# A change to a kernel

A Trainium2 kernel in Tile for eight cores. Each change is traced through the code before it is run; then its result is given, and at the end why.

## The inputs

From the reference program:

~~~python
kernel_name = 'mk_seq_postln_d1_jaxref_r4_7eecaf'
~~~

The reference program's inputs, by name, type and shape, before any split over the cores:

~~~text
L0_attn_x: bfloat16 [16, 512, 256]
L0_attn_qkv_w: bfloat16 [256, 768]
L0_attn_qkv_b: bfloat16 [768]
L0_attn_rq_w: bfloat16 [256, 64]
L0_attn_rq_b: bfloat16 [64]
L0_attn_rkv_w: bfloat16 [256, 128]
L0_attn_rkv_b: bfloat16 [128]
L0_attn_rout_w: bfloat16 [64, 256]
L0_attn_rout_b: bfloat16 [256]
L0_attn_out_w: bfloat16 [256, 256]
L0_attn_out_b: bfloat16 [256]
L0_attn_gl_w: bfloat16 [16, 1]
L0_attn_gr_w: bfloat16 [16, 1]
L0_ffn_w_up: bfloat16 [1024, 256]
L0_ffn_w_down: bfloat16 [256, 1024]
~~~

## The kernel

This version passes the check below. Parts that the changes do not touch are left out, as marked.

~~~python
import numpy as np
import ml_dtypes
from concourse import bass, mybir
from concourse.libnrt import ArmIdentity, get_dma_mask_from_physical
from concourse.kernels.custom_comms.operand import DstId, remote_transfer
BF = mybir.dt.bfloat16
F32 = mybir.dt.float32
ACTF = mybir.ActivationFunctionType
OP = mybir.AluOpType
AX = mybir.AxisListType
ENG = mybir.EngineType
FORCE = False
PIECES = [(0, 0, 256), (0, 256, 256)] + [(1, 128 * m, 128) for m in range(4)]
def input_shard_spec():
    return {"L0_attn_x": (("core_a", "core_b", "hbm"), None, None)}
def _consts():
    bf = ml_dtypes.bfloat16
    p = np.arange(128)
    a = p[:, None]
    r = p[None, :]
    c = {}
    c["ident"] = np.eye(128)
    c["pool"] = (a // 8 == np.arange(16)[None, :])
    c["own"] = a < r
    prev = (a >= r) & ~((a == 0) & (r == 0))
    c["prev"] = prev
    c["blk"] = (a // 16 == r // 16)
    tok = np.arange(512)[None, :]
    c["lm"] = ((a % 64) < tok // 8)
    NEG = -1e30
    first = np.concatenate([np.zeros((128, 128), bool), (a < r).T], axis=1)
    rest = np.concatenate([prev.T, (a < r).T], axis=1)
    c["rm"] = np.where(np.concatenate([first, rest, rest, rest], axis=1), 0.0, NEG)
    lr = [np.tile(np.arange(64)[None, :] < (128 * n + a) // 8, (1, 2)) for n in range(4)]
    c["lrm"] = np.where(np.concatenate(lr, axis=1), 0.0, NEG)
    off, arrs, o = {}, [], 0
    for k, v in c.items():
        off[k] = (o, o + v.shape[1])
        o += v.shape[1]
        arrs.append(v.astype(np.float32))
    bfarr = np.concatenate(arrs, axis=1).astype(bf)
    km = (a // 16 == np.arange(8)[None, :]).astype(np.float32)
    sm = np.zeros((128, 4, 20), np.float32)
    sm[0, 0, :16] = 1
    sm[:8, 0, 16:] = 1
    sm = sm.reshape(128, 80)
    misc = np.zeros((128, 8), np.float32)
    misc[:, 0] = -0.5
    misc[:, 1] = 0.5
    misc[:, 2] = 1e-5
    misc[:, 3] = -16.0
    fparr = np.concatenate([km, sm, 1.0 - sm, misc, np.ones((128, 128))], axis=1).astype(np.float32)
    return bfarr, off, fparr
# ... lines 54 to 60 left out
def _arrivals(arm):
# ... lines 62 to 66 left out
    return n
def _bcast(ap, n, pos):
    l = [list(e) for e in ap.ap]
    l.insert(pos, [0, n])
    return bass.AP(ap.tensor, ap.offset, l)
def kernel(tc, ins, outs):
# ... lines 73 to 78 left out
    V, S, G, T = nc.vector, nc.scalar, nc.gpsimd, nc.tensor
    from contextlib import ExitStack
    with ExitStack() as es:
        cpool = es.enter_context(tc.sbuf_pool(name="cst", bufs=1))
        wk = es.enter_context(tc.sbuf_pool(name="wk", bufs=2))
        psS = es.enter_context(tc.psum_pool(name="psS", bufs=2))
        psA = es.enter_context(tc.psum_pool(name="psA", bufs=1))
        psG = es.enter_context(tc.psum_pool(name="psG", bufs=3))
        dpool = es.enter_context(tc.tile_pool(name="land", bufs=1, space=bass.MemoryType.DRAM))
        land = [dpool.tile([8, PIECES[i][2], 256], BF, name=f"ld{i}") for i in range(6)]
        ov = out.rearrange("(r b) s d -> b r s d", b=2)
        def ct(shape, dt, name):
            return cpool.tile(shape, dt, name=name)
# ... lines 92 to 103 left out
        def W(k, v):
            return cb[:, off[k][0]:off[k][1]]
# ... lines 106 to 114 left out
        S.activation(out=wrm[:, 0:1], in_=zz[:, 0:1], func=ACTF.Exp)
        wps = psA.tile([128, 512], F32, name="wps", tag="A")
# ... lines 117 to 141 left out
        ident = W("ident", 0)
# ... lines 143 to 149 left out
        misc = cf[:, 168:176]
        ones_f = cf[:, 176:304]
        xT = [ct([128, 2, 512], BF, f"xT{b}") for b in range(2)]
# ... lines 153 to 160 left out
        rvb = ct([128, 2, 2, 34], BF, "rvb")
        dens = ct([128, 8, 20], F32, "dens")
        lo = ct([128, 8, 384], BF, "lo")
        lT = [ct([128, 3, 512], BF, f"lT{b}") for b in range(2)]
        uT = [ct([128, 2, 512], BF, f"uT{b}") for b in range(2)]
        bc = ct([128, 8], F32, "bc")
        for t in range(2):
            V.tensor_copy(out=kmk[0][t][:, :, 0:128], in_=_bcast(zz[:, 0:128], 8, 1))
        V.tensor_copy(out=kmk[1][0][:], in_=_bcast(zz[:], 8, 1))
        G.memset(rvb[:], 0.0)
        for jj in range(2):
# ... lines 172 to 184 left out
        def kmk_dma(b, t, q):
            for j in range(8):
                q[j % len(q)].dma_start(out=kmk[b][t][16 * j:16 * j + 16, j, 128:640], in_=kT[b][16 * j:16 * j + 16, t, :])
        def f_x(b):
            for k in range(2):
                px = psG.tile([128, 512], BF, name="px", tag="G")
# ... lines 191 to 193 left out
        def f_bias():
            pb = psG.tile([128, 8], BF, name="pbc", tag="G")
            T.transpose(pb[:], brow[:], ident[0:8, 0:8])
            V.tensor_copy(out=bc[:, 0:6], in_=pb[:, 0:6])
        def f_k(b, t, eng):
            pk = psG.tile([128, 512], F32, name="pk", tag="G")
# ... lines 200 to 207 left out
        def f_q(b, t):
            pq = psG.tile([128, 512], F32, name="pq", tag="G")
# ... lines 210 to 218 left out
        def f_v(b, ms):
            for m in ms:
                pv = psG.tile([128, 256], F32, name="pv", tag="G")
# ... lines 222 to 225 left out
        def f_pool(b):
            pp = psG.tile([128, 2, 64], F32, name="pp", tag="G")
# ... lines 228 to 231 left out
        def f_rq(b):
            pr = psG.tile([128, 512], F32, name="pr", tag="G")
# ... lines 234 to 236 left out
        def f_rk(b):
            prk = psG.tile([128, 128], F32, name="prk", tag="G")
# ... lines 239 to 251 left out
        def lat_scores(b):
            pls = []
            for p in range(2):
                pz = psG.tile([128, 512], F32, name="pz", tag="G")
                T.matmul(pz[:], lhsT=rkb[:, b, p, :], rhs=rqT[:, b, :], start=True, stop=True)
                pl = wk.tile([128, 512], BF, name=f"pl{p}")
                S.activation(out=pl[:], in_=pz[:], func=ACTF.Exp, scale=0.25)
                V.tensor_tensor(out=pl[:], in0=pl[:], in1=lm, op=OP.mult)
                pls.append(pl)
            return pls
        def scores(b, n, t, prev):
            ps = psS.tile([128, 1024], F32, name="ps", tag="S")
            c = 128 * n + (0 if prev else 128)
            for j in range(8):
                T.matmul(ps[:, 128 * j:128 * j + 128], lhsT=kmk[b][t][:, j, c:c + 128], rhs=qT[b][:, t, 128 * n:128 * n + 128], start=True, stop=True)
            pt = wk.tile([128, 1024], BF, name="pt", bufs=6)
            S.activation(out=pt[:], in_=ps[:], func=ACTF.Exp, bias=misc[:, 3:4], scale=0.25)
            pm = pt[:].rearrange("p (h r) -> p h r", h=8)
            if not prev and t == 1 and n in (0, 2, 3):
                G.affine_select(out=pm, in_=pm, pattern=[[0, 8], [1, 128]], base=-1, channel_multiplier=-1, compare_op=OP.is_ge, fill=0.0)
            elif prev:
                G.affine_select(out=pm, in_=pm, pattern=[[0, 8], [-128, 128]], base=-1, channel_multiplier=129, compare_op=OP.is_ge, fill=0.0)
            else:
                V.tensor_tensor(out=pm, in0=pm, in1=_bcast(own_m, 8, 1), op=OP.mult)
            return pt
        def av(b, n, t, tiles, pa):
# ... lines 278 to 283 left out
        def finish_block(b, n, pls, pa):
            for p in range(2):
                T.matmul(pa[:, 272 + 34 * p:306 + 34 * p], lhsT=pls[p][:, 128 * n:128 * n + 128], rhs=rvb[:, b, p, :], start=True, stop=True)
            hp = tc.high_priority(400)
            hp.__enter__()
            pav = pa[:, 0:340].rearrange("p (h e) -> p h e", e=17)
            dn = dens[:, 4 * b + n, :]
            V.tensor_tensor(out=dn, in0=pav[:, :, 16], in1=smask[:, n, :], op=OP.add)
            rc = wk.tile([128, 20], F32, name="rc")
            V.reciprocal(out=rc[:], in_=dn)
            V.tensor_tensor(out=lo[:, 4 * b + n, 0:320].rearrange("p (h e) -> p h e", e=16), in0=pav[:, :, 0:16], in1=_bcast(rc[:], 16, 2), op=OP.mult)
            hp.__exit__(None, None, None)
        pls = {}
        pend = []
        pas = {}
        def flush():
            b, n, t, tiles = pend.pop(0)
            if t == 0:
                pas[b, n] = psA.tile([128, 512], F32, name="pa", tag="A")
            av(b, n, t, tiles, pas[b, n])
            if t == 1:
                finish_block(b, n, pls[b], pas[b, n])
        def step(b, n, t, fl=1):
            tiles = [scores(b, n, t, False)]
            if n > 0:
                tiles.append(scores(b, n, t, True))
            pend.append((b, n, t, tiles))
            for _ in range(fl):
                flush()
        def flag(bs):
            w = 80 * len(bs)
            d = dens[:, 4 * bs[0]:4 * bs[0] + 4 * len(bs), :].rearrange("p m h -> p (m h)")
            hp = tc.high_priority(400)
            hp.__enter__()
            c1 = wk.tile([128, 160], BF, name="c1")
            V.tensor_scalar(out=c1[:, 0:w], in0=d, scalar1=1e-30, scalar2=None, op0=OP.is_ge)
            c2 = wk.tile([128, 160], BF, name="c2")
            V.scalar_tensor_tensor(out=c2[:, 0:w], in0=d, scalar=1e30, in1=c1[:, 0:w], op0=OP.is_le, op1=OP.mult)
            hp.__exit__(None, None, None)
            return c2, w
        def load_flag(c2, w):
            pf = psG.tile([1, 160], F32, name="pf", tag="G")
            T.matmul(pf[:, 0:w], lhsT=ones_b[:], rhs=c2[:, 0:w], start=True, stop=True)
            fi = wk.tile([1, 1], mybir.dt.int32, name="fi")
            with nc.allow_low_precision("exact count"):
                V.tensor_reduce(out=fi[:], in_=pf[:, 0:w], axis=AX.X, op=OP.add)
            return fi, 128 * w
        def safe_attention(b):
            rm = W("rm", 0).rearrange("p (n c) -> p n c", n=4)
            lrm = W("lrm", 0).rearrange("p (n c) -> p n c", n=4)
            with tc.For_i(0, 4, 1) as n:
                q0 = bass.ds(n * 128, 128)
                pa = psG.tile([128, 512], F32, name="spa", tag="G")
                for u in range(10):
                    lat = u >= 8
                    t, jp = u // 4, u % 4
                    w = 64 if lat else 256
                    ps = psG.tile([128, 2, w], F32, name="sps", tag="G")
                    if lat:
                        T.matmul(ps[:].rearrange("p a c -> p (a c)"), lhsT=rqT[:, b, q0], rhs=rkb[:, b, u - 8, :], start=True, stop=True)
                        madd = lrm[:, bass.ds(n, 1), :].rearrange("p o (a c) -> p (o a) c", a=2)
                    else:
                        for i in range(2):
                            T.matmul(ps[:, i, :], lhsT=qT[b][:, t, q0], rhs=kmk[b][t][:, 2 * jp + i, bass.ds(n * 128, 256)], start=True, stop=True)
                        madd = _bcast(rm[:, bass.ds(n, 1), :].rearrange("p o c -> p (o c)"), 2, 1)
                    sm = wk.tile([128, 2, w], F32, name=f"sm{w}", bufs=1)
                    V.scalar_tensor_tensor(out=sm[:], in0=ps[:], scalar=0.25, in1=madd, op0=OP.mult, op1=OP.add)
                    mx = wk.tile([128, 2], F32, name="mx", bufs=1)
                    V.tensor_reduce(out=mx[:], in_=sm[:], axis=AX.X, op=OP.max)
                    V.tensor_scalar(out=mx[:], in0=mx[:], scalar1=-1.0, scalar2=None, op0=OP.mult)
                    sp = wk.tile([128, 2, w], BF, name=f"sp{w}", bufs=1)
                    for i in range(2):
                        S.activation(out=sp[:, i, :], in_=sm[:, i, :], func=ACTF.Exp, bias=mx[:, i:i + 1], scale=1.0)
                    nt = w // 64
                    pt = psG.tile([128, 4, 128], BF, name="spt", tag="G")
                    flat = sp[:].rearrange("p a c -> p (a c)")
                    nt = w * 2 // 128
                    for i in range(nt):
                        T.transpose(pt[:, i, :], flat[:, 128 * i:128 * i + 128], ident)
                    st = wk.tile([128, 4, 128], BF, name="sst", bufs=1)
                    V.tensor_copy(out=st[:, 0:nt, :], in_=pt[:, 0:nt, :])
                    if lat:
                        p = u - 8
                        T.matmul(pa[:, 272 + 34 * p:306 + 34 * p], lhsT=st[:, 0, :], rhs=rvb[:, b, p, :], start=True, stop=True)
                    else:
                        for i in range(2):
                            h = 8 * t + 2 * jp + i
                            for k in range(2):
                                T.matmul(pa[:, 17 * h:17 * h + 17], lhsT=st[:, 2 * i + k, :],
                                         rhs=vF[b][:, bass.ds(n + k, 1), 17 * h:17 * h + 17].rearrange("p o e -> p (o e)"), start=k == 0, stop=k == 1)
                pav = pa[:, 0:340].rearrange("p (h e) -> p h e", e=17)
                rc = wk.tile([128, 20], F32, name="src", bufs=1)
                V.reciprocal(out=rc[:], in_=pav[:, :, 16])
                V.tensor_tensor(out=rc[:], in0=rc[:], in1=nsmask[:, bass.ds(n, 1), :].rearrange("p o h -> p (o h)"), op=OP.mult)
                V.tensor_tensor(out=lo[:, bass.ds(n + 4 * b, 1), 0:320].rearrange("p o (h e) -> p (o h) e", e=16), in0=pav[:, :, 0:16], in1=_bcast(rc[:], 16, 2), op=OP.mult)
        def guard(bs, flagged, after=ACTF.Exp):
            fi, full = flagged
            r = nc.values_load(fi[0:1, 0:1], min_val=0, max_val=full)
            with tc.If(r < (1000000 if FORCE else full), preferred_fallthrough_block=False):
                for b in bs:
                    safe_attention(b)
                if after != ACTF.Exp:
                    S.activation(out=wrm[:, 1:2], in_=zz[:, 0:1], func=after)
        glb = ct([128, 128], BF, "glb")
        grb = ct([128, 128], BF, "grb")
        rwT = ct([128, 2, 128], BF, "rwT")
        RG = ct([128, 256], BF, "RG")
        RW = ct([128, 256], BF, "RW")
        nwr = ct([128, 256], BF, "nwr")
        woh = ct([128, 2, 256], BF, "woh")
        ones_b = ct([128, 1], BF, "onesb")
        V.memset(ones_b[:], 1.0)
        def gate_weights():
            pt_ = psG.tile([128, 260], BF, name="prt", tag="G")
# ... lines 398 to 407 left out
            pg = psG.tile([128, 512], F32, name="pg", tag="G")
# ... lines 409 to 415 left out
        wuT = ct([128, 2, 1024], BF, "wuT")
        wdT = ct([128, 8, 256], BF, "wdT")
        def ternary(src, which):
            sc = wk.tile([128, 2048], BF, name=f"sc{which}", bufs=1)
            ab = wk.tile([128, 1], F32, name="ab")
            S.activation(out=sc[:], in_=src[:], func=ACTF.Abs, accum_out=ab[:])
            yield
            pb = psG.tile([128, 1], F32, name="pb", tag="G")
            T.matmul(pb[:], lhsT=ones_f, rhs=ab[:], start=True, stop=True)
            th = wk.tile([128, 2], F32, name="th")
            V.tensor_scalar(out=th[:, 0:1], in0=pb[:], scalar1=0.5 / 262144.0, scalar2=None, op0=OP.mult)
            V.tensor_scalar(out=th[:, 1:2], in0=pb[:], scalar1=-0.5 / 262144.0, scalar2=None, op0=OP.mult)
            ng = wk.tile([128, 2048], BF, name=f"ng{which}", bufs=1)
# ... lines 429 to 435 left out
            for hf in range(2):
                pw = psG.tile([128, 1024], BF, name="pw", tag="G")
# ... lines 438 to 441 left out
                else:
                    for f4 in range(4):
                        ft = 4 * hf + f4
                        for dt in range(2):
                            T.transpose(pw[:, 256 * f4 + 128 * dt:256 * f4 + 128 * dt + 128], ng[:, 1024 * dt + 128 * ft:1024 * dt + 128 * ft + 128], ident)
                    V.tensor_copy(out=wdT[:, 4 * hf:4 * hf + 4, :], in_=pw[:].rearrange("p (f d) -> p f d", f=4))
                yield
        xn = ct([128, 2, 4, 256], BF, "xn")
        xnT = [[ct([128, 2, 256], BF, f"xnT{b}{mp}") for mp in range(2)] for b in range(2)]
        t1s = ct([128, 8], F32, "t1s")
        e2s = ct([128, 8], F32, "e2s")
        def gate(b):
            for n in range(4):
                ptr = psG.tile([128, 384], BF, name="ptr", tag="G")
                for t in range(3):
                    T.transpose(ptr[:, 128 * t:128 * t + 128], lo[:, 4 * b + n, 128 * t:128 * t + 128], ident)
                V.tensor_copy(out=lT[b][:, :, 128 * n:128 * n + 128], in_=ptr[:].rearrange("p (t c) -> p t c", t=3))
                if n % 2:
                    yield
            for t in range(2):
                pz = psG.tile([128, 512], F32, name="pgz", tag="G")
                T.matmul(pz[:], lhsT=glb[:], rhs=lT[b][:, t, :], start=True, stop=False)
                T.matmul(pz[:], lhsT=RG[:, 128 * t:128 * t + 128], rhs=lT[b][:, 2, :], start=False, stop=True)
                th = wk.tile([128, 512], BF, name="gth")
                S.activation(out=th[:], in_=pz[:], func=ACTF.Tanh, scale=0.5)
                pr = psG.tile([128, 512], F32, name="pgr", tag="G")
                T.matmul(pr[:], lhsT=ident, rhs=lT[b][:, t, :], start=True, stop=False)
                T.matmul(pr[:], lhsT=nwr[:, 128 * t:128 * t + 128], rhs=lT[b][:, 2, :], start=False, stop=True)
                V.scalar_tensor_tensor(out=uT[b][:, t, :], in0=th[:], scalar=1.0, in1=pr[:], op0=OP.add, op1=OP.mult)
                yield
        def ln1(b, mp):
            hp = tc.high_priority(300)
            hp.__enter__()
            po = psG.tile([128, 2, 256], F32, name="po", tag="G")
            mv = wk.tile([128, 2, 2], F32, name="mv")
            c = slice(4 * b + 2 * mp, 4 * b + 2 * mp + 2)
            for i in range(2):
                m = 2 * mp + i
                sl = slice(128 * m, 128 * m + 128)
                for t in range(2):
                    T.matmul(po[:, i, :], lhsT=uT[b][:, t, sl], rhs=woh[:, t, :], start=t == 0, stop=False)
                T.matmul(po[:, i, :], lhsT=lT[b][:, 2, sl], rhs=RW[:], start=False, stop=False)
                for k in range(2):
                    T.matmul(po[:, i, 128 * k:128 * k + 128], lhsT=xT[b][:, k, sl], rhs=ident, start=False, stop=k == 1)
            for i in range(2):
                st = wk.tile([128, 6], F32, name="st")
                V.bn_stats(out=st[:], in_=po[:, i, :])
                V.bn_aggr(out=mv[:, i, :], in_=st[:])
            vv = wk.tile([128, 2, 2], F32, name="vv")
            V.tensor_tensor(out=vv[:], in0=_bcast(mv[:, :, 1], 2, 2), in1=_bcast(misc[:, 2:6:3], 2, 1), op=OP.add)
            rs = wk.tile([128, 2, 2], F32, name="rs")
            G.tensor_tensor(out=rs[:], in0=vv[:], in1=_bcast(misc[:, 0:2], 2, 1), op=OP.pow)
            t1 = t1s[:, c]
            V.tensor_tensor(out=t1, in0=rs[:, :, 0], in1=rs[:, :, 1], op=OP.mult)
            V.tensor_scalar(out=t1, in0=t1, scalar1=1e-8, scalar2=None, op0=OP.add)
            V.reciprocal(out=t1, in_=t1)
            s2 = wk.tile([128, 2], F32, name="s2")
            V.tensor_tensor(out=s2[:], in0=rs[:, :, 0], in1=t1, op=OP.mult)
            nb = wk.tile([128, 2], F32, name="nb")
            V.scalar_tensor_tensor(out=nb[:, 0:1], in0=mv[:, 0, 0:1], scalar=-1.0, in1=s2[:, 0:1], op0=OP.mult, op1=OP.mult)
            V.scalar_tensor_tensor(out=e2s[:, c], in0=t1, scalar=1e-5, in1=t1, op0=OP.mult, op1=OP.mult)
            if b == 0:
                V.tensor_scalar(out=xn[:, b, 2 * mp, :], in0=po[:, 0, :], scalar1=mv[:, 0, 0:1], scalar2=s2[:, 0:1], op0=OP.subtract, op1=OP.mult)
            else:
                S.activation(out=xn[:, b, 2 * mp, :], in_=po[:, 0, :], func=ACTF.Identity, bias=nb[:, 0:1], scale=s2[:, 0:1])
            V.tensor_scalar(out=xn[:, b, 2 * mp + 1, :], in0=po[:, 1, :], scalar1=mv[:, 1, 0:1], scalar2=s2[:, 1:2], op0=OP.subtract, op1=OP.mult)
            hp.__exit__(None, None, None)
            yield
        def xnorm_t(b, mp):
            xnp = psG.tile([128, 2, 2, 128], BF, name="xnp", tag="G")
            for i in range(2):
                for k in range(2):
                    T.transpose(xnp[:, k, i, :], xn[:, b, 2 * mp + i, 128 * k:128 * k + 128], ident)
            V.tensor_copy(out=xnT[b][mp][:].rearrange("p k (i c) -> p k i c", i=2), in_=xnp[:])
            yield
        hT = [[[ct([128, 4, 256], BF, f"hT{b}{mp}{q}") for q in range(2)] for mp in range(2)] for b in range(2)]
        h2 = [[[ct([128, 4, 256], BF, f"h2{b}{mp}{q}") for q in range(2)] for mp in range(2)] for b in range(2)]
        om = [ct([128, PIECES[i][2] // 128, 256], BF, f"om{i}") for i in range(6)]
        def up(b, mp):
            for q in range(2):
                ph = psS.tile([128, 4, 256], F32, name="ph", tag="S")
                for i in range(4):
                    ft = 4 * q + i
                    for k in range(2):
                        T.matmul(ph[:, i, :], lhsT=wuT[:, k, 128 * ft:128 * ft + 128], rhs=xnT[b][mp][:, k, :], start=k == 0, stop=k == 1)
                hh = hT[b][mp][q]
                S.activation(out=hh[:], in_=ph[:], func=ACTF.Gelu)
                eng = G if b == 0 and q == 0 else V
                eng.tensor_tensor(out=h2[b][mp][q][:], in0=hh[:], in1=hh[:], op=OP.mult)
                yield
        def down(b, mp):
            c = slice(4 * b + 2 * mp, 4 * b + 2 * mp + 2)
            pss = psG.tile([128, 2], F32, name="pss", tag="G")
            pds = psS.tile([128, 2, 512], F32, name="pds", tag="S")
            ri = wk.tile([128, 2], F32, name="ri")
            mv = wk.tile([128, 2, 2], F32, name="mw")
            y = wk.tile([128, 2, 256], F32, name="y")
            rs = wk.tile([128, 2], F32, name="rt")
            for mm in range(2):
                for ft in range(8):
                    T.matmul(pss[:, mm:mm + 1], lhsT=h2[b][mp][ft // 4][:, ft % 4, 128 * mm:128 * mm + 128], rhs=ones_b[:], start=ft == 0, stop=ft == 7)
            for i in range(2):
                sl = slice(128 * i, 128 * i + 128)
                for ft in range(8):
                    T.matmul(pds[:, i, 0:256], lhsT=hT[b][mp][ft // 4][:, ft % 4, sl], rhs=wdT[:, ft, :], start=ft == 0, stop=ft == 7)
            yield
            if b == 0:
                V.tensor_scalar(out=ri[:], in0=pss[:], scalar1=1.0 / 1024.0, scalar2=None, op0=OP.mult)
                G.tensor_tensor(out=ri[:], in0=ri[:], in1=_bcast(misc[:, 1], 2, 1), op=OP.pow)
            else:
                S.activation(out=ri[:], in_=pss[:], func=ACTF.Sqrt, scale=1.0 / 1024.0)
            V.tensor_scalar(out=ri[:], in0=ri[:], scalar1=1e-8, scalar2=None, op0=OP.add)
            V.reciprocal(out=ri[:], in_=ri[:])
            V.tensor_tensor(out=ri[:], in0=ri[:], in1=t1s[:, c], op=OP.mult)
            yield
            for i in range(2):
                m = 2 * mp + i
                V.scalar_tensor_tensor(out=y[:, i, :], in0=pds[:, i, 0:256], scalar=ri[:, i:i + 1], in1=xn[:, b, m, :], op0=OP.mult, op1=OP.add)
                st = wk.tile([128, 6], F32, name="su")
                V.bn_stats(out=st[:], in_=y[:, i, :])
                V.bn_aggr(out=mv[:, i, :], in_=st[:])
                if b == 1:
                    S.activation(out=rs[:, i:i + 1], in_=mv[:, i, 1:2], func=ACTF.Sqrt, bias=e2s[:, 4 * b + m:4 * b + m + 1], scale=1.0)
                    V.reciprocal(out=rs[:, i:i + 1], in_=rs[:, i:i + 1])
                    V.tensor_scalar(out=om[2 + m][:, 0, :], in0=y[:, i, :], scalar1=mv[:, i, 0:1], scalar2=rs[:, i:i + 1], op0=OP.subtract, op1=OP.mult)
            if b == 0:
                vv = wk.tile([128, 2], F32, name="vw")
                V.tensor_tensor(out=vv[:], in0=mv[:, :, 1], in1=e2s[:, c], op=OP.add)
                G.tensor_tensor(out=rs[:], in0=vv[:], in1=_bcast(misc[:, 0], 2, 1), op=OP.pow)
                for i in range(2):
                    V.tensor_scalar(out=om[mp][:, i, :], in0=y[:, i, :], scalar1=mv[:, i, 0:1], scalar2=rs[:, i:i + 1], op0=OP.subtract, op1=OP.mult)
            yield
        def send(cc, ids):
            for arm in tc.SwitchCoreId([ENG.Pool, ENG.SP], n=128):
                me = arm.logical % 8
                if me == 0:
                    if ids[0] == 0:
                        cc.wait_entry_barrier(synchronizes=[l[:] for l in land])
                    for i in ids:
                        cc.wait_inc(cc.sems[i], _arrivals(arm), acquire=[land[i][:]])
                    for i in ids:
                        b, o, w = PIECES[i]
                        nc.sync.dma_start(out=ov[b, 0, o:o + w, :].rearrange("(m p) d -> p m d", p=128), in_=om[i][:])
                        nc.sync.dma_start(out=ov[b, 1:8, o:o + w, :], in_=land[i][1:8])
                else:
                    tgt = _target(arm)
                    mask = get_dma_mask_from_physical(int(arm), int(tgt))
                    for i in ids:
                        cc.remote_dma_fused([remote_transfer(
                            dst_ids=[DstId(tgt.pa.rid, tgt.pa.pnc)], dma_engine_mask=mask,
                            remote_sem=cc.sems[i].sem, src=om[i][:],
                            dst=land[i][me].rearrange("(m p) d -> p m d", p=128))])
        def run(g, k=1000):
            for _ in range(k):
                if next(g, 0) == 0:
                    return
        def chain(*gs):
            for g in gs:
                yield from g
        def gap(k):
            for _ in range(k):
                yield
        def weave(main, fill, k):
            while next(main, 0) != 0:
                run(fill, k)
            run(fill)
        es.enter_context(tc.manual_schedule(engines={ENG.PE, ENG.Activation}))
        t0, t1_ = ternary(wun, 0), ternary(wdn, 1)
# ... lines 610 to 628 left out
        pls[0] = lat_scores(0)
# ... lines 630 to 647 left out
        step(1, 0, 0)
        run(t1_, 1)
        step(1, 0, 1)
        pls[1] = lat_scores(1)
        run(gw)
        run(t1_, 1)
        f0 = load_flag(*flag([0]))
        step(1, 1, 0)
        run(t0)
        guard([0], f0)
        step(1, 1, 1)
        g0 = gate(0)
        run(g0, 2)
        step(1, 2, 0)
        run(g0, 1)
        step(1, 2, 1)
        run(g0)
        step(1, 3, 0)
        run(ln1(0, 0))
        step(1, 3, 1)
        run(ln1(0, 1))
        run(t1_)
        flush()
        run(xnorm_t(0, 0))
        u = up(0, 0)
        run(u, 1)
        flush()
        f1 = flag([1])
        with tc.collective(replica_groups=[list(range(8))], shared_outs=[l[:] for l in land], sems=6) as cc:
            run(xnorm_t(0, 1))
            f1 = load_flag(*f1)
            run(u)
            guard([1], f1, ACTF.Gelu)
            g1 = gate(1)
            run(g1, 2)
            u = up(0, 1)
            run(u, 1)
            run(g1, 1)
            run(u)
            run(g1)
            d0, d1 = down(0, 0), down(0, 1)
            run(d0, 1)
            run(ln1(1, 0))
            run(ln1(1, 1))
            run(d1, 1)
            run(d0)
            send(cc, [0])
            run(d1)
            send(cc, [1])
            for mp in range(2):
                run(xnorm_t(1, mp))
                run(up(1, mp))
            d0, d1 = down(1, 0), down(1, 1)
            run(d0, 1)
            run(d1, 1)
            run(d0)
            run(d1)
            send(cc, [2, 3, 4, 5])
~~~

## The check

Each version is built for the chip and then run in the instruction-level simulator with its race detector on. The run must end, and the outputs must be finite and agree with the reference within bounds. A version can fail by a data race, a semaphore race, a deadlock, NaN or inf, wrong values, a read of memory that it has not written, or a refusal by the build. The simulator fills memory that was never written with NaN and refuses most reads of bytes that still belong to an earlier tile. Tile gives a tile its slot at its first write; tiles of one tag take their slots in the order in which the code first writes them, while other ready work may be reordered; a deadlock over slots is found when the kernel is built.

## Change 1, to the kernel above

~~~diff
--- before.py
+++ after.py
@@ -10,7 +10,7 @@
 AX = mybir.AxisListType
 ENG = mybir.EngineType
 FORCE = False
-PIECES = [(0, 0, 256), (0, 256, 256)] + [(1, 128 * m, 128) for m in range(4)]
+PIECES = [(0, 0, 256), (0, 256, 256), (1, 0, 256), (1, 256, 128), (1, 384, 128)]
 def input_shard_spec():
     return {"L0_attn_x": (("core_a", "core_b", "hbm"), None, None)}
 def _consts():
@@ -85,7 +85,7 @@
         psA = es.enter_context(tc.psum_pool(name="psA", bufs=1))
         psG = es.enter_context(tc.psum_pool(name="psG", bufs=3))
         dpool = es.enter_context(tc.tile_pool(name="land", bufs=1, space=bass.MemoryType.DRAM))
-        land = [dpool.tile([8, PIECES[i][2], 256], BF, name=f"ld{i}") for i in range(6)]
+        land = [dpool.tile([8, PIECES[i][2], 256], BF, name=f"ld{i}") for i in range(len(PIECES))]
         ov = out.rearrange("(r b) s d -> b r s d", b=2)
         def ct(shape, dt, name):
             return cpool.tile(shape, dt, name=name)
@@ -161,8 +161,8 @@
         rvb = ct([128, 2, 2, 34], BF, "rvb")
         dens = ct([128, 8, 20], F32, "dens")
         lo = ct([128, 8, 384], BF, "lo")
-        lT = [ct([128, 3, 512], BF, f"lT{b}") for b in range(2)]
-        uT = [ct([128, 2, 512], BF, f"uT{b}") for b in range(2)]
+        lT = [[ct([128, 3, 256], BF, f"lT{b}{h}") for h in range(2)] for b in range(2)]
+        uT = [[ct([128, 2, 256], BF, f"uT{b}{h}") for h in range(2)] for b in range(2)]
         bc = ct([128, 8], F32, "bc")
         for t in range(2):
             V.tensor_copy(out=kmk[0][t][:, :, 0:128], in_=_bcast(zz[:, 0:128], 8, 1))
@@ -267,7 +267,7 @@
             pt = wk.tile([128, 1024], BF, name="pt", bufs=6)
             S.activation(out=pt[:], in_=ps[:], func=ACTF.Exp, bias=misc[:, 3:4], scale=0.25)
             pm = pt[:].rearrange("p (h r) -> p h r", h=8)
-            if not prev and t == 1 and n in (0, 2, 3):
+            if not prev and t == 1 and (n in (0, 2) or n == 3 and b == 0):
                 G.affine_select(out=pm, in_=pm, pattern=[[0, 8], [1, 128]], base=-1, channel_multiplier=-1, compare_op=OP.is_ge, fill=0.0)
             elif prev:
                 G.affine_select(out=pm, in_=pm, pattern=[[0, 8], [-128, 128]], base=-1, channel_multiplier=129, compare_op=OP.is_ge, fill=0.0)
@@ -289,11 +289,13 @@
             pav = pa[:, 0:340].rearrange("p (h e) -> p h e", e=17)
             dn = dens[:, 4 * b + n, :]
             V.tensor_tensor(out=dn, in0=pav[:, :, 16], in1=smask[:, n, :], op=OP.add)
+            if n == 3 or (n == 1 and b == 1):
+                flags[b, n] = flag(b, 0 if b == 0 else n - 1, n + 1)
             rc = wk.tile([128, 20], F32, name="rc")
             V.reciprocal(out=rc[:], in_=dn)
             V.tensor_tensor(out=lo[:, 4 * b + n, 0:320].rearrange("p (h e) -> p h e", e=16), in0=pav[:, :, 0:16], in1=_bcast(rc[:], 16, 2), op=OP.mult)
             hp.__exit__(None, None, None)
-        pls = {}
+        pls, flags = {}, {}
         pend = []
         pas = {}
         def flush():
@@ -310,28 +312,25 @@
             pend.append((b, n, t, tiles))
             for _ in range(fl):
                 flush()
-        def flag(bs):
-            w = 80 * len(bs)
-            d = dens[:, 4 * bs[0]:4 * bs[0] + 4 * len(bs), :].rearrange("p m h -> p (m h)")
-            hp = tc.high_priority(400)
-            hp.__enter__()
-            c1 = wk.tile([128, 160], BF, name="c1")
+        def flag(b, n0, n1):
+            w = 20 * (n1 - n0)
+            d = dens[:, 4 * b + n0:4 * b + n1, :].rearrange("p m h -> p (m h)")
+            c1 = wk.tile([128, 80], BF, name="c1")
             V.tensor_scalar(out=c1[:, 0:w], in0=d, scalar1=1e-30, scalar2=None, op0=OP.is_ge)
-            c2 = wk.tile([128, 160], BF, name="c2")
+            c2 = wk.tile([128, 80], BF, name="c2")
             V.scalar_tensor_tensor(out=c2[:, 0:w], in0=d, scalar=1e30, in1=c1[:, 0:w], op0=OP.is_le, op1=OP.mult)
-            hp.__exit__(None, None, None)
             return c2, w
         def load_flag(c2, w):
-            pf = psG.tile([1, 160], F32, name="pf", tag="G")
+            pf = psG.tile([1, 80], F32, name="pf", tag="G")
             T.matmul(pf[:, 0:w], lhsT=ones_b[:], rhs=c2[:, 0:w], start=True, stop=True)
             fi = wk.tile([1, 1], mybir.dt.int32, name="fi")
             with nc.allow_low_precision("exact count"):
                 V.tensor_reduce(out=fi[:], in_=pf[:, 0:w], axis=AX.X, op=OP.add)
             return fi, 128 * w
-        def safe_attention(b):
+        def safe_attention(b, n0, n1):
             rm = W("rm", 0).rearrange("p (n c) -> p n c", n=4)
             lrm = W("lrm", 0).rearrange("p (n c) -> p n c", n=4)
-            with tc.For_i(0, 4, 1) as n:
+            with tc.For_i(n0, n1, 1) as n:
                 q0 = bass.ds(n * 128, 128)
                 pa = psG.tile([128, 512], F32, name="spa", tag="G")
                 for u in range(10):
@@ -376,12 +375,11 @@
                 V.reciprocal(out=rc[:], in_=pav[:, :, 16])
                 V.tensor_tensor(out=rc[:], in0=rc[:], in1=nsmask[:, bass.ds(n, 1), :].rearrange("p o h -> p (o h)"), op=OP.mult)
                 V.tensor_tensor(out=lo[:, bass.ds(n + 4 * b, 1), 0:320].rearrange("p o (h e) -> p (o h) e", e=16), in0=pav[:, :, 0:16], in1=_bcast(rc[:], 16, 2), op=OP.mult)
-        def guard(bs, flagged, after=ACTF.Exp):
+        def guard(part, flagged, after=ACTF.Exp):
             fi, full = flagged
             r = nc.values_load(fi[0:1, 0:1], min_val=0, max_val=full)
             with tc.If(r < (1000000 if FORCE else full), preferred_fallthrough_block=False):
-                for b in bs:
-                    safe_attention(b)
+                safe_attention(*part)
                 if after != ACTF.Exp:
                     S.activation(out=wrm[:, 1:2], in_=zz[:, 0:1], func=after)
         glb = ct([128, 128], BF, "glb")
@@ -446,130 +444,126 @@
                             T.transpose(pw[:, 256 * f4 + 128 * dt:256 * f4 + 128 * dt + 128], ng[:, 1024 * dt + 128 * ft:1024 * dt + 128 * ft + 128], ident)
                     V.tensor_copy(out=wdT[:, 4 * hf:4 * hf + 4, :], in_=pw[:].rearrange("p (f d) -> p f d", f=4))
                 yield
-        xn = ct([128, 2, 4, 256], BF, "xn")
+        xn = [[ct([128, 2, 256], BF, f"xn{b}{h}") for h in range(2)] for b in range(2)]
         xnT = [[ct([128, 2, 256], BF, f"xnT{b}{mp}") for mp in range(2)] for b in range(2)]
-        t1s = ct([128, 8], F32, "t1s")
-        e2s = ct([128, 8], F32, "e2s")
-        def gate(b):
-            for n in range(4):
-                ptr = psG.tile([128, 384], BF, name="ptr", tag="G")
+        r1_t = {}
+        def gate_l(b, h):
+            ptr = psG.tile([128, 2, 384], BF, name="ptr", tag="G")
+            for i in range(2):
                 for t in range(3):
-                    T.transpose(ptr[:, 128 * t:128 * t + 128], lo[:, 4 * b + n, 128 * t:128 * t + 128], ident)
-                V.tensor_copy(out=lT[b][:, :, 128 * n:128 * n + 128], in_=ptr[:].rearrange("p (t c) -> p t c", t=3))
-                if n % 2:
-                    yield
+                    T.transpose(ptr[:, i, 128 * t:128 * t + 128], lo[:, 4 * b + 2 * h + i, 128 * t:128 * t + 128], ident)
+            V.tensor_copy(out=lT[b][h][:].rearrange("p t (i c) -> p i t c", i=2), in_=ptr[:].rearrange("p i (t c) -> p i t c", t=3))
+        def gate_z(b, h):
+            l = lT[b][h]
+            pz = psG.tile([128, 2, 256], F32, name="pgz", tag="G")
             for t in range(2):
-                pz = psG.tile([128, 512], F32, name="pgz", tag="G")
-                T.matmul(pz[:], lhsT=glb[:], rhs=lT[b][:, t, :], start=True, stop=False)
-                T.matmul(pz[:], lhsT=RG[:, 128 * t:128 * t + 128], rhs=lT[b][:, 2, :], start=False, stop=True)
-                th = wk.tile([128, 512], BF, name="gth")
-                S.activation(out=th[:], in_=pz[:], func=ACTF.Tanh, scale=0.5)
-                pr = psG.tile([128, 512], F32, name="pgr", tag="G")
-                T.matmul(pr[:], lhsT=ident, rhs=lT[b][:, t, :], start=True, stop=False)
-                T.matmul(pr[:], lhsT=nwr[:, 128 * t:128 * t + 128], rhs=lT[b][:, 2, :], start=False, stop=True)
-                V.scalar_tensor_tensor(out=uT[b][:, t, :], in0=th[:], scalar=1.0, in1=pr[:], op0=OP.add, op1=OP.mult)
-                yield
-        def ln1(b, mp):
-            hp = tc.high_priority(300)
-            hp.__enter__()
+                T.matmul(pz[:, t, :], lhsT=glb[:], rhs=l[:, t, :], start=True, stop=False)
+                T.matmul(pz[:, t, :], lhsT=RG[:, 128 * t:128 * t + 128], rhs=l[:, 2, :], start=False, stop=True)
+            th = wk.tile([128, 512], BF, name="gth")
+            S.activation(out=th[:], in_=pz[:].rearrange("p t c -> p (t c)"), func=ACTF.Tanh, scale=0.5)
+            pr = psG.tile([128, 2, 256], F32, name="pgr", tag="G")
+            for t in range(2):
+                T.matmul(pr[:, t, :], lhsT=ident, rhs=l[:, t, :], start=True, stop=False)
+                T.matmul(pr[:, t, :], lhsT=nwr[:, 128 * t:128 * t + 128], rhs=l[:, 2, :], start=False, stop=True)
+            return th, pr
+        def gate_u(b, h, th, pr):
+            V.scalar_tensor_tensor(out=uT[b][h][:].rearrange("p t c -> p (t c)"), in0=th[:], scalar=1.0, in1=pr[:].rearrange("p t c -> p (t c)"), op0=OP.add, op1=OP.mult)
+        def ln1(b, h):
             po = psG.tile([128, 2, 256], F32, name="po", tag="G")
             mv = wk.tile([128, 2, 2], F32, name="mv")
-            c = slice(4 * b + 2 * mp, 4 * b + 2 * mp + 2)
-            for i in range(2):
-                m = 2 * mp + i
-                sl = slice(128 * m, 128 * m + 128)
+            for i in range(2):
+                sl = slice(128 * i, 128 * i + 128)
+                xl = slice(256 * h + 128 * i, 256 * h + 128 * i + 128)
+                for k in range(2):
+                    T.matmul(po[:, i, 128 * k:128 * k + 128], lhsT=xT[b][:, k, xl], rhs=ident, start=k == 0, stop=False, skip_group_check=True)
+                T.matmul(po[:, i, :], lhsT=lT[b][h][:, 2, sl], rhs=RW[:], start=False, stop=False, skip_group_check=True)
                 for t in range(2):
-                    T.matmul(po[:, i, :], lhsT=uT[b][:, t, sl], rhs=woh[:, t, :], start=t == 0, stop=False)
-                T.matmul(po[:, i, :], lhsT=lT[b][:, 2, sl], rhs=RW[:], start=False, stop=False)
-                for k in range(2):
-                    T.matmul(po[:, i, 128 * k:128 * k + 128], lhsT=xT[b][:, k, sl], rhs=ident, start=False, stop=k == 1)
+                    T.matmul(po[:, i, :], lhsT=uT[b][h][:, t, sl], rhs=woh[:, t, :], start=False, stop=t == 1, skip_group_check=True)
+            yield
             for i in range(2):
                 st = wk.tile([128, 6], F32, name="st")
                 V.bn_stats(out=st[:], in_=po[:, i, :])
                 V.bn_aggr(out=mv[:, i, :], in_=st[:])
             vv = wk.tile([128, 2, 2], F32, name="vv")
-            V.tensor_tensor(out=vv[:], in0=_bcast(mv[:, :, 1], 2, 2), in1=_bcast(misc[:, 2:6:3], 2, 1), op=OP.add)
+            V.tensor_tensor(out=vv[:], in0=_bcast(mv[:, :, 1], 2, 1), in1=_bcast(misc[:, 2:6:3], 2, 2), op=OP.add)
             rs = wk.tile([128, 2, 2], F32, name="rs")
-            G.tensor_tensor(out=rs[:], in0=vv[:], in1=_bcast(misc[:, 0:2], 2, 1), op=OP.pow)
-            t1 = t1s[:, c]
-            V.tensor_tensor(out=t1, in0=rs[:, :, 0], in1=rs[:, :, 1], op=OP.mult)
-            V.tensor_scalar(out=t1, in0=t1, scalar1=1e-8, scalar2=None, op0=OP.add)
-            V.reciprocal(out=t1, in_=t1)
+            G.tensor_tensor(out=rs[:], in0=vv[:], in1=_bcast(_bcast(misc[:, 1], 2, 1), 2, 1), op=OP.pow)
+            yield
+            d = wk.tile([128, 2], F32, name="d")
+            V.scalar_tensor_tensor(out=d[:], in0=rs[:, 0, :], scalar=1e-8, in1=rs[:, 1, :], op0=OP.mult, op1=OP.add)
             s2 = wk.tile([128, 2], F32, name="s2")
-            V.tensor_tensor(out=s2[:], in0=rs[:, :, 0], in1=t1, op=OP.mult)
-            nb = wk.tile([128, 2], F32, name="nb")
-            V.scalar_tensor_tensor(out=nb[:, 0:1], in0=mv[:, 0, 0:1], scalar=-1.0, in1=s2[:, 0:1], op0=OP.mult, op1=OP.mult)
-            V.scalar_tensor_tensor(out=e2s[:, c], in0=t1, scalar=1e-5, in1=t1, op0=OP.mult, op1=OP.mult)
-            if b == 0:
-                V.tensor_scalar(out=xn[:, b, 2 * mp, :], in0=po[:, 0, :], scalar1=mv[:, 0, 0:1], scalar2=s2[:, 0:1], op0=OP.subtract, op1=OP.mult)
-            else:
-                S.activation(out=xn[:, b, 2 * mp, :], in_=po[:, 0, :], func=ACTF.Identity, bias=nb[:, 0:1], scale=s2[:, 0:1])
-            V.tensor_scalar(out=xn[:, b, 2 * mp + 1, :], in0=po[:, 1, :], scalar1=mv[:, 1, 0:1], scalar2=s2[:, 1:2], op0=OP.subtract, op1=OP.mult)
-            hp.__exit__(None, None, None)
+            V.reciprocal(out=s2[:], in_=d[:])
+            for i in range(2):
+                V.tensor_scalar(out=xn[b][h][:, i, :], in0=po[:, i, :], scalar1=mv[:, i, 0:1], scalar2=s2[:, i:i + 1], op0=OP.subtract, op1=OP.mult)
+            r1 = r1_t[b, h] = wk.tile([128, 2], F32, name=f"r1{b}{h}", bufs=1)
+            V.reciprocal(out=r1[:], in_=rs[:, 0, :])
+            V.tensor_tensor(out=r1[:], in0=r1[:], in1=d[:], op=OP.mult)
             yield
         def xnorm_t(b, mp):
             xnp = psG.tile([128, 2, 2, 128], BF, name="xnp", tag="G")
             for i in range(2):
                 for k in range(2):
-                    T.transpose(xnp[:, k, i, :], xn[:, b, 2 * mp + i, 128 * k:128 * k + 128], ident)
+                    T.transpose(xnp[:, k, i, :], xn[b][mp][:, i, 128 * k:128 * k + 128], ident)
             V.tensor_copy(out=xnT[b][mp][:].rearrange("p k (i c) -> p k i c", i=2), in_=xnp[:])
             yield
         hT = [[[ct([128, 4, 256], BF, f"hT{b}{mp}{q}") for q in range(2)] for mp in range(2)] for b in range(2)]
-        h2 = [[[ct([128, 4, 256], BF, f"h2{b}{mp}{q}") for q in range(2)] for mp in range(2)] for b in range(2)]
-        om = [ct([128, PIECES[i][2] // 128, 256], BF, f"om{i}") for i in range(6)]
-        def up(b, mp):
-            for q in range(2):
-                ph = psS.tile([128, 4, 256], F32, name="ph", tag="S")
-                for i in range(4):
-                    ft = 4 * q + i
-                    for k in range(2):
-                        T.matmul(ph[:, i, :], lhsT=wuT[:, k, 128 * ft:128 * ft + 128], rhs=xnT[b][mp][:, k, :], start=k == 0, stop=k == 1)
-                hh = hT[b][mp][q]
-                S.activation(out=hh[:], in_=ph[:], func=ACTF.Gelu)
-                eng = G if b == 0 and q == 0 else V
-                eng.tensor_tensor(out=h2[b][mp][q][:], in0=hh[:], in1=hh[:], op=OP.mult)
-                yield
-        def down(b, mp):
-            c = slice(4 * b + 2 * mp, 4 * b + 2 * mp + 2)
+        h2 = [[[ct([128, 4, 256], BF, f"h2{mp}{q}") for q in range(2)] for mp in range(2)]] * 2
+        om = [ct([128, PIECES[i][2] // 128, 256], BF, f"om{i}") for i in range(len(PIECES))]
+        def up(b, mp, q):
+            ph = psS.tile([128, 4, 256], F32, name="ph", tag="S")
+            for i in range(4):
+                ft = 4 * q + i
+                for k in range(2):
+                    T.matmul(ph[:, i, :], lhsT=wuT[:, k, 128 * ft:128 * ft + 128], rhs=xnT[b][mp][:, k, :], start=k == 0, stop=k == 1)
+            S.activation(out=hT[b][mp][q][:], in_=ph[:], func=ACTF.Gelu)
+        def square(b, mp, q, eng):
+            hh = hT[b][mp][q]
+            eng.tensor_tensor(out=h2[b][mp][q][:], in0=hh[:], in1=hh[:], op=OP.mult)
+        def down(b, mp, fast):
             pss = psG.tile([128, 2], F32, name="pss", tag="G")
-            pds = psS.tile([128, 2, 512], F32, name="pds", tag="S")
-            ri = wk.tile([128, 2], F32, name="ri")
+            for i in range(2):
+                for ft in range(8):
+                    T.matmul(pss[:, i:i + 1], lhsT=h2[b][mp][ft // 4][:, ft % 4, 128 * i:128 * i + 128], rhs=ones_b[:], start=ft == 0, stop=ft == 7)
+            pds = psA.tile([128, 2, 256], F32, name="pda", tag="A") if mp == 0 else psG.tile([128, 2, 256], F32, name="pdg", tag="G")
+            for i in range(2):
+                for ft in range(8):
+                    T.matmul(pds[:, i, :], lhsT=hT[b][mp][ft // 4][:, ft % 4, 128 * i:128 * i + 128], rhs=wdT[:, ft, :], start=ft == 0 and i == 0, stop=False, skip_group_check=True)
+            sq = wk.tile([128, 2], F32, name="sq")
+            if fast:
+                S.activation(out=sq[:], in_=pss[:], func=ACTF.Sqrt, scale=1.0 / 1024.0)
+            else:
+                V.tensor_scalar(out=sq[:], in0=pss[:], scalar1=1.0 / 1024.0, scalar2=None, op0=OP.mult)
+                G.tensor_tensor(out=sq[:], in0=sq[:], in1=_bcast(misc[:, 1], 2, 1), op=OP.pow)
+            yield
+            w = wk.tile([128, 2], F32, name="w")
+            V.scalar_tensor_tensor(out=w[:], in0=sq[:], scalar=1e-8, in1=r1_t[b, mp][:], op0=OP.add, op1=OP.mult)
+            dg = wk.tile([128, 2, 128], BF, name="dg")
+            for i in range(2):
+                V.tensor_scalar(out=dg[:, i, :], in0=ident, scalar1=w[:, i:i + 1], scalar2=None, op0=OP.mult)
+            for i in range(2):
+                T.matmul(pds[:, i, :], lhsT=dg[:, i, :], rhs=xn[b][mp][:, i, :], start=False, stop=True, skip_group_check=True)
+            V.tensor_scalar(out=sq[:], in0=sq[:], scalar1=1e-8, scalar2=None, op0=OP.add)
+            ep = wk.tile([128, 2], F32, name="ep")
+            V.scalar_tensor_tensor(out=ep[:], in0=sq[:], scalar=1e-5, in1=sq[:], op0=OP.mult, op1=OP.mult)
+            yield
             mv = wk.tile([128, 2, 2], F32, name="mw")
-            y = wk.tile([128, 2, 256], F32, name="y")
             rs = wk.tile([128, 2], F32, name="rt")
-            for mm in range(2):
-                for ft in range(8):
-                    T.matmul(pss[:, mm:mm + 1], lhsT=h2[b][mp][ft // 4][:, ft % 4, 128 * mm:128 * mm + 128], rhs=ones_b[:], start=ft == 0, stop=ft == 7)
-            for i in range(2):
-                sl = slice(128 * i, 128 * i + 128)
-                for ft in range(8):
-                    T.matmul(pds[:, i, 0:256], lhsT=hT[b][mp][ft // 4][:, ft % 4, sl], rhs=wdT[:, ft, :], start=ft == 0, stop=ft == 7)
-            yield
-            if b == 0:
-                V.tensor_scalar(out=ri[:], in0=pss[:], scalar1=1.0 / 1024.0, scalar2=None, op0=OP.mult)
-                G.tensor_tensor(out=ri[:], in0=ri[:], in1=_bcast(misc[:, 1], 2, 1), op=OP.pow)
-            else:
-                S.activation(out=ri[:], in_=pss[:], func=ACTF.Sqrt, scale=1.0 / 1024.0)
-            V.tensor_scalar(out=ri[:], in0=ri[:], scalar1=1e-8, scalar2=None, op0=OP.add)
-            V.reciprocal(out=ri[:], in_=ri[:])
-            V.tensor_tensor(out=ri[:], in0=ri[:], in1=t1s[:, c], op=OP.mult)
-            yield
-            for i in range(2):
-                m = 2 * mp + i
-                V.scalar_tensor_tensor(out=y[:, i, :], in0=pds[:, i, 0:256], scalar=ri[:, i:i + 1], in1=xn[:, b, m, :], op0=OP.mult, op1=OP.add)
+            for i in range(2):
                 st = wk.tile([128, 6], F32, name="su")
-                V.bn_stats(out=st[:], in_=y[:, i, :])
+                V.bn_stats(out=st[:], in_=pds[:, i, :])
                 V.bn_aggr(out=mv[:, i, :], in_=st[:])
-                if b == 1:
-                    S.activation(out=rs[:, i:i + 1], in_=mv[:, i, 1:2], func=ACTF.Sqrt, bias=e2s[:, 4 * b + m:4 * b + m + 1], scale=1.0)
+                if fast:
+                    S.activation(out=rs[:, i:i + 1], in_=mv[:, i, 1:2], func=ACTF.Sqrt, bias=ep[:, i:i + 1], scale=1.0)
+            if not fast:
+                vv = wk.tile([128, 2], F32, name="vw")
+                V.tensor_tensor(out=vv[:], in0=mv[:, :, 1], in1=ep[:], op=OP.add)
+                G.tensor_tensor(out=rs[:], in0=vv[:], in1=_bcast(misc[:, 0], 2, 1), op=OP.pow)
+            yield
+            for i in range(2):
+                if fast:
                     V.reciprocal(out=rs[:, i:i + 1], in_=rs[:, i:i + 1])
-                    V.tensor_scalar(out=om[2 + m][:, 0, :], in0=y[:, i, :], scalar1=mv[:, i, 0:1], scalar2=rs[:, i:i + 1], op0=OP.subtract, op1=OP.mult)
-            if b == 0:
-                vv = wk.tile([128, 2], F32, name="vw")
-                V.tensor_tensor(out=vv[:], in0=mv[:, :, 1], in1=e2s[:, c], op=OP.add)
-                G.tensor_tensor(out=rs[:], in0=vv[:], in1=_bcast(misc[:, 0], 2, 1), op=OP.pow)
-                for i in range(2):
-                    V.tensor_scalar(out=om[mp][:, i, :], in0=y[:, i, :], scalar1=mv[:, i, 0:1], scalar2=rs[:, i:i + 1], op0=OP.subtract, op1=OP.mult)
+                o = om[3 + i][:, 0, :] if (b, mp) == (1, 1) else om[2 * b + mp][:, i, :]
+                V.tensor_scalar(out=o, in0=pds[:, i, :], scalar1=mv[:, i, 0:1], scalar2=rs[:, i:i + 1], op0=OP.subtract, op1=OP.mult)
             yield
         def send(cc, ids):
             for arm in tc.SwitchCoreId([ENG.Pool, ENG.SP], n=128):
@@ -651,55 +645,84 @@
         pls[1] = lat_scores(1)
         run(gw)
         run(t1_, 1)
-        f0 = load_flag(*flag([0]))
+        f0 = load_flag(*flags[0, 3])
         step(1, 1, 0)
         run(t0)
-        guard([0], f0)
+        guard((0, 0, 4), f0)
         step(1, 1, 1)
-        g0 = gate(0)
-        run(g0, 2)
+        gate_l(0, 0)
+        gate_l(0, 1)
         step(1, 2, 0)
-        run(g0, 1)
+        run(t1_, 1)
+        z00 = gate_z(0, 0)
         step(1, 2, 1)
-        run(g0)
-        step(1, 3, 0)
-        run(ln1(0, 0))
-        step(1, 3, 1)
-        run(ln1(0, 1))
+        gate_u(0, 0, *z00)
+        z01 = gate_z(0, 1)
+        f10 = load_flag(*flags[1, 1])
         run(t1_)
-        flush()
-        run(xnorm_t(0, 0))
-        u = up(0, 0)
-        run(u, 1)
-        flush()
-        f1 = flag([1])
-        with tc.collective(replica_groups=[list(range(8))], shared_outs=[l[:] for l in land], sems=6) as cc:
-            run(xnorm_t(0, 1))
-            f1 = load_flag(*f1)
-            run(u)
-            guard([1], f1, ACTF.Gelu)
-            g1 = gate(1)
-            run(g1, 2)
-            u = up(0, 1)
-            run(u, 1)
-            run(g1, 1)
-            run(u)
-            run(g1)
-            d0, d1 = down(0, 0), down(0, 1)
-            run(d0, 1)
-            run(ln1(1, 0))
-            run(ln1(1, 1))
-            run(d1, 1)
-            run(d0)
-            send(cc, [0])
-            run(d1)
-            send(cc, [1])
-            for mp in range(2):
-                run(xnorm_t(1, mp))
-                run(up(1, mp))
-            d0, d1 = down(1, 0), down(1, 1)
-            run(d0, 1)
-            run(d1, 1)
-            run(d0)
-            run(d1)
-            send(cc, [2, 3, 4, 5])
+        l00, l01, l10, l11 = [ln1(b, mp) for b in range(2) for mp in range(2)]
+        MAN = {ENG.PE, ENG.Activation, ENG.DVE, ENG.Pool}
+        with tc.manual_schedule(engines=MAN):
+            step(1, 3, 0)
+            gate_u(0, 1, *z01)
+        with tc.collective(replica_groups=[list(range(8))], shared_outs=[l[:] for l in land], sems=len(PIECES)) as cc:
+            guard((1, 0, 2), f10)
+            with tc.manual_schedule(engines=MAN):
+                step(1, 3, 1)
+                run(l00, 2)
+                gate_l(1, 0)
+                run(l01, 2)
+                z10 = gate_z(1, 0)
+                run(l00)
+                flush()
+                gate_u(1, 0, *z10)
+                run(l01)
+                run(l10, 2)
+                flush()
+                f11 = load_flag(*flags[1, 3])
+                run(xnorm_t(0, 0))
+                up(0, 0, 0)
+                run(xnorm_t(0, 1))
+                up(0, 0, 1)
+                run(l10)
+                square(0, 0, 0, G)
+            guard((1, 2, 4), f11, ACTF.Gelu)
+            with tc.manual_schedule(engines=MAN):
+                d00, d01, d10, d11 = [down(b, mp, (b, mp) == (1, 1)) for b in range(2) for mp in range(2)]
+                gate_l(1, 1)
+                up(0, 1, 0)
+                square(0, 0, 1, V)
+                z11 = gate_z(1, 1)
+                square(0, 1, 0, G)
+                gate_u(1, 1, *z11)
+                up(0, 1, 1)
+                run(l11, 2)
+                run(xnorm_t(1, 0))
+                square(0, 1, 1, G)
+                run(d00, 1)
+                up(1, 0, 0)
+                run(l11)
+                run(xnorm_t(1, 1))
+                run(d00, 1)
+                up(1, 0, 1)
+                square(1, 0, 0, V)
+                run(d00, 1)
+                run(d01, 1)
+                up(1, 1, 0)
+                square(1, 0, 1, V)
+                run(d00)
+                run(d01, 1)
+                up(1, 1, 1)
+                square(1, 1, 0, V)
+                run(d01, 1)
+                run(d10, 1)
+                square(1, 1, 1, V)
+                run(d01)
+                run(d10, 1)
+                run(d11, 1)
+                run(d10, 1)
+            send(cc, [0, 1])
+            with tc.manual_schedule(engines=MAN):
+                run(d10)
+                run(d11)
+            send(cc, [2, 3, 4])
~~~

### Trace

1. Hunks in order.
- `PIECES`: six pieces become five; piece 2 is batch 1 rows 0 to 255, pieces 3 and 4 have 128 rows each. `land`, `om` and `sems` follow the length.
- `lT`, `uT`: split into 256-token halves.
- `scores`: the own mask for b=1, n=3, t=1 moves from G to V.
- `finish_block`, `flag`, `load_flag`: flags are made per block range; `c1`, `c2` and `pf` narrow to 80.
- `safe_attention`, `guard`: take a block range.
- `xn`, `gate`, `ln1`: split, `t1s` and `e2s` go, with new algebra and new `r1` tiles.
- `h2`: one set for both batches. `up`, `square`, `down`: split; `pds` moves from tag S to A or G and takes the residual on TensorE.
- Main order: nested `manual_schedule` with DVE and Pool, three guards, two sends.

2. Pieces. `down` picks `om[3 + i][:, 0, :]` for (1,1), else `om[2 * b + mp][:, i, :]`. (0,0) gives 0, (0,1) gives 1, (1,0) gives 2; each is [128,2,256]. (1,1) gives 3 and 4, each [128,1,256], at offsets 256 and 384. The final `send(cc, [2, 3, 4])` uses semaphores 2 to 4 of five. `_arrivals` is left out, but it takes no piece argument, and 256-row pieces already used it. Indices and shapes agree.

3. Are the flags made before they are loaded? The closing pair of `flush()` calls after `step(1, 3, 1)` shows two entries left pending after each batch-1 step. After `step(1, 0, 1)` these are (1,0,0) and (1,0,1), so (0,3) is finished and `flags[0, 3]` exists. After `step(1, 2, 1)`, (1,1) is finished and `flags[1, 1]` exists. The last `flush()` makes `flags[1, 3]` just before its load. Widths are 80, 40, 40 and full counts 10240, 5120, 5120; `dens[:, 4 * b + n0:4 * b + n1, :]` is written by then, the current block by the line above the flag.

4. Do guards still precede the consumers of `lo`? `gate_l(0, *)` follows `guard((0, 0, 4), f0)`; `gate_l(1, 0)` follows `guard((1, 0, 2), f10)`; `gate_l(1, 1)` follows `guard((1, 2, 4), f11, ACTF.Gelu)`. Blocks (1,2) and (1,3) finish before the last guard. Loop bounds 2 to 4 give `lo` rows 6 and 7. Every correction lands before its reader.

5. Written bits in `ln1`. `po` is 2*256*4 = 2048 bytes, one bank. For i=0, k=0 starts and clears the bank; k=1 finds clear bits in columns 128 to 255 and overwrites; `RW` and both `uT` matmuls add. For i=1, k=0 clears the bank again, but the Trainium skill's PSUM page says that only bits are cleared, not data, and half 0 is complete. k=1 overwrites its own columns. The sums are right.

6. Could `pds` lose a half? Only `ft == 0 and i == 0` starts. Half 1's ft=0 meets clear bits and overwrites, ft=1 to 7 add; later `dg` times `xn` adds on both halves with no start. No other group enters that bank while the tile lives. `pss`, with a start for each column, finishes column 0 before column 1 starts. `gate_z` also completes t=0 before t=1 starts.

7. The `ln1` algebra. Misc columns 2 and 5 hold 1e-5 and 0. The new broadcasts give `vv[:, j, i] = var_i + eps_j`, and power 0.5 gives a=sqrt(var+1e-5) and c=sqrt(var). `d` = 1e-8*a + c, `s2` = 1/d; the old form (1/a)/(c/a+1e-8) is the same. `r1` = d/a, the inverse of the old `t1`.

8. The `down` algebra. The old y was pds*t1/(q+1e-8) + xn. The new sum is pds + (q+1e-8)*r1*xn = y*w. The old epsilon 1e-5*t1² times w² is 1e-5*(q+1e-8)², which is `ep`. `w` reads `sq` before the in-place addition on the same program path. The scale w cancels in the last normalisation. `dg` in bf16 rounds the residual weight by at most about 0.4 %, of the order of the bf16 tensors around it.

9. `h2 = [...] * 2` aliases both batches. Does b=1 overwrite squares still wanted? `square(1, 0, 0, V)` is written after the first `run(d00, 1)`, whose `pss` matmuls read h2 half 0; `square(1, 1, 0, V)` is after `run(d01, 1)`. Tile's tracked write-after-read dependency orders them. d10 starts after `square(1, 0, 1, V)`, d11 after `square(1, 1, 1, V)`. No stale square is read.

10. G slots, three banks, counted in program order. Before the first batch-1 guard: pgr00 is consumed by `gate_u`, then pgr01 with `pf` or `pw` makes two; `gate_u(0, 1, *z01)` leaves zero. After it: po00 1, `ptr` 2 then back to 1, po01 2, pgz10 3, released by Tanh, pgr10 3; `run(l00)` makes 2, `gate_u` 1, `run(l01)` 0. po10 with `pf` or `xnp` makes 2, and `run(l10)` 0. The safe path therefore enters each guard with all three slots.

11. The last section: pgz11/pgr11 peak at 2 and drain. po11 1, `xnp` 2, pss00 2; `run(l11)` 0. pss01 and pdg01 2, pss01 drains; pss10 2; `run(d01)` ends pdg01; pss11 and pdg11 at most 2. Tag A: the last `pa` ends at the second `flush()`; pda00 ends at `run(d00)`, before d10 takes A. S holds one `ph` at a time, emptied by Gelu. No slot cycle appears.

12. Working tiles with two slots: `mv` and ln1's `rs` live at most for l00 and l01. `sq` passes from d10 to d11; `mw`/`rt` from d00 to d01 to d10. In the batch-1 steps `pt` peaks at 6 of 6, as three pending entries need. `r1` has its own tag per (b,h). With four engines in program order, dependencies point forward only.

13. Operand legality. G touches only SBUF: `vv`, `rs`, `sq`, `hh`. `gate_u` and `bn_stats` each take one PSUM input. `ptr` is 1536 bytes in bf16, read by V. SBUF falls: `h2` halves and `y` goes, against a small `dg`. `skip_group_check` and the nested `manual_schedule` stay in doubt: the Trainium skill does not say anything about either.

14. Sends. `send(cc, [0, 1])` follows completed d00 and d01, so `om[0]` and `om[1]` are written; ids[0]==0 keeps the entry barrier. The second send follows `run(d10)` and `run(d11)`. Pool work of d10 precedes the switch, and d11 uses ACT for its roots.

15. Weighing: no fault was found. The riskiest new access is the delayed residual accumulation into `pds`; `start=ft == 0 and i == 0` with a bank of its own closes it. The forecast is a pass, with the remaining doubt on builder handling of nested manual order.

Verdict before the run: it passes the check (chance of passing: 80 in 100).

### Result

The version passed the check.

## Why change 1 passed

A near version deadlocked:

~~~text
concourse.bass_interp.DeadlockException: Deadlock detected!
Tile sps_1422 (needed by I-1408, BassTileConditionalBlock from kernel.py::381) is waiting for a slot of tag 'G' of pool 'psG' (bufs=3); only 1 of that tag's slots is held (by po_1378), but this control-flow block can't start until as many are free as its body uses.
If the tiles on a line above must be live at the same time, raise bufs= for their tag or give some of them another tag.
Core 0, ins I-1635, InstMatmult from kernel.py::266 deadlocked waiting for instruction I-1408, BassTileConditionalBlock from kernel.py::381 to start in instruction I-1635
[cut]
~~~

From that version to this one:

~~~diff
--- before.py
+++ after.py
@@ -528,5 +528,5 @@
             for i in range(2):
                 for ft in range(8):
-                    T.matmul(pds[:, i, :], lhsT=hT[b][mp][ft // 4][:, ft % 4, 128 * i:128 * i + 128], rhs=wdT[:, ft, :], start=ft == 0, stop=False, skip_group_check=True)
+                    T.matmul(pds[:, i, :], lhsT=hT[b][mp][ft // 4][:, ft % 4, 128 * i:128 * i + 128], rhs=wdT[:, ft, :], start=ft == 0 and i == 0, stop=False, skip_group_check=True)
             sq = wk.tile([128, 2], F32, name="sq")
             if fast:
@@ -666,10 +666,9 @@
             step(1, 3, 0)
             gate_u(0, 1, *z01)
-            run(l00, 1)
         with tc.collective(replica_groups=[list(range(8))], shared_outs=[l[:] for l in land], sems=len(PIECES)) as cc:
             guard((1, 0, 2), f10)
             with tc.manual_schedule(engines=MAN):
                 step(1, 3, 1)
-                run(l00, 1)
+                run(l00, 2)
                 gate_l(1, 0)
                 run(l01, 2)
~~~

The easiest place to break is the slot count at a guard. The body of `safe_attention` first writes `spa`, `sps` and `spt`, all `tag="G"`, and `psG` has `bufs=3`. The rule comes from the message: the "control-flow block can't start until as many are free as its body uses". So no G tile may be live across a `guard`.

In the passing version the last work before `guard((1, 0, 2), f10)` is `gate_u(0, 1, *z01)`, which reads the last live tile, `pgr`. `run(l00, 2)` comes after the guard. Before the third guard, `run(l10)` reads the last `po`.

The near version wrote `run(l00, 1)` ahead of that guard. One trip of `ln1` stops at the first `yield`, after the `po` matmuls. The last reads of `po`, the `V.tensor_scalar` lines into `xn`, come only after the second `yield`, behind the guard in program order. The message names this: `sps_1422` lacks a slot, `po_1378` holds one, and I-1408, the conditional block, cannot start. I-1635 is likely a `scores` matmul of `step(1, 3, 1)`, queued behind the block. The block waits for `po` and the readers of `po` wait for the block.

The cycle was found while building, so that version gives no program.

The trace in hindsight. The forecast was right. Step 10 decided it: counted in program order, G stands at zero before both batch-1 guards, so each gets all three slots. Recounted, its sequence holds: 1, 2, 1, 2, 3, 3, 2, 1, 0 for l00 and l01, then 2 and 0 for l10. It did not count the guard of batch 0; there `pf` and `pw` are read before the guard, and no G tile is carried across.

Step 15 named the `pds` accumulation as riskiest instead; step 6 closes that soundly.



Step 3 takes two pending entries from the closing `flush()` calls, since the early steps are left out; step 2 leans on `_arrivals`. The pass settles the doubt over `skip_group_check` and nested `manual_schedule` for build and simulator only; a chip run is not run.

To carry over. When work is moved ahead of a Tile `If` whose body uses every slot of a tag, check that each tile of that tag written before the block and not used in its body has its last reader before it too. A generator stopped at an early `yield` can leave one live.
